# A change to a kernel

A Trainium2 kernel in Tile for eight cores. Each change is traced through the code before it is run; then its result is given, and at the end why.

## The inputs

From the reference program:

~~~python
kernel_name = 'mk_adj_resnorm_d4_adj_r2_e2d566'
~~~

The reference program's inputs, by name, type and shape, before any split over the cores:

~~~text
x: bfloat16 [4096, 128]
adj: bfloat16 [4096, 4096]
L0_gnn_W_in: bfloat16 [128, 128]
L0_gnn_W_out: bfloat16 [128, 128]
L1_gnn_t: bfloat16 [1]
L1_gnn_alpha: bfloat16 [1]
L1_gnn_W: bfloat16 [128, 128]
L1_gnn_b: bfloat16 [128]
L2_gnn_W0: bfloat16 [3, 128, 128]
L2_gnn_b0: bfloat16 [128]
L2_gnn_W1: bfloat16 [3, 128, 128]
L2_gnn_b1: bfloat16 [128]
L3_gnn_beta1: bfloat16 [1]
L3_gnn_beta2: bfloat16 [1]
~~~

## The kernel

This version passes the check below.

~~~python
import heapq
from concourse import mybir
import concourse.bass as bass
from concourse.masks import make_identity
F32 = mybir.dt.float32
BF = mybir.dt.bfloat16
OP = mybir.AluOpType
ACT = mybir.ActivationFunctionType
AX = mybir.AxisListType
NC = 8
N = 4096
R = N // NC
H = 128
NT = R // 128
EPS = 1e-5
SHIFT = 20.0
BETA_MAX = 18.0
PIECE = 0.53
LAND = {2: 1.8, 3: 2.6}
def input_shard_spec():
    return {"adj": (("core_a", "core_b", "hbm"), None)}
def kernel(tc, ins, outs):
    nc = tc.nc
    with tc.sbuf_pool(name="persist", bufs=1) as sb, tc.sbuf_pool(name="work", bufs=4) as wk, \
            tc.psum_pool(name="psum", bufs=1) as ps:
        _body(tc, nc, ins, outs, sb, wk, ps)
class Line:
    def __init__(self):
        self.now, self.n, self.heap = 0.0, 0, []
    def add(self, gen, after=0.0):
        self.n += 1
        heapq.heappush(self.heap, (self.now + after, self.n, gen))
    def run(self):
        while self.heap:
            self.now, _, gen = heapq.heappop(self.heap)
            try:
                self.add(gen, next(gen))
            except StopIteration:
                pass
def _body(tc, nc, ins, outs, sb, wk, ps):
    ps2 = tc.psum_pool(name="psum_small", bufs=1)
    psq = ps2.__enter__()
    adj, x = ins["adj"], ins["x"]
    ve, ac, pe, gp = nc.vector, nc.scalar, nc.tensor, nc.gpsimd
    def acc(name, dt=F32, w=512):
        return ps.tile([128, w], dt, name=name, tag="acc", bufs=4)
    def pq_(name, dt=F32, w=512):
        return psq.tile([128, w], dt, name=name, tag="pq", bufs=3)
    def tp_(name, dt=BF, w=512):
        return psq.tile([128, w], dt, name=name, tag="tp", bufs=1)
    A = [sb.tile([128, NT, R], BF, name=f"A{c}") for c in range(NC)]
    AT = sb.tile([128, NT, NC, R], BF, name="AT")
    X0 = sb.tile([128, NC, NT, H], BF, name="X0")
    xo = sb.tile([128, NT, H], BF, name="xo")
    ident = sb.tile([128, 128], BF, name="ident")
    make_identity(nc, ident[:])
    for c in range(NC):
        if c == 1:
            pid = nc.sync.partition_id()
            nc.sync.dma_start(out=xo[:], in_=x[bass.ds(pid * R, R), :].rearrange("(p t) f -> p t f", t=NT))
        if c == 0:
            for u in range(0, NT, 2):
                nc.sync.dma_start(out=A[0][:, u:u + 2, :],
                                  in_=adj[:, 0:R].rearrange("(p t) j -> p t j", t=NT)[:, u:u + 2, :])
            continue
        if c == NC - 2:
            nc.sync.dma_start(out=X0[:], in_=x.rearrange("(c p t) f -> p c t f", c=NC, t=NT))
        nc.sync.dma_start(out=A[c][:],
                          in_=adj[:, c * R:(c + 1) * R].rearrange("(p t) j -> p t j", t=NT))
    def wload(name, ap):
        w = sb.tile([128, H], BF, name=name)
        nc.sync.dma_start(out=w[:], in_=ap)
        return w
    Win = wload("Win", ins["L0_gnn_W_in"][:, :])
    Wout = wload("Wout", ins["L0_gnn_W_out"][:, :])
    W1n = wload("W1n", ins["L1_gnn_W"][:, :])
    sc = sb.tile([128, 3], BF, name="sc")
    for i, nm in enumerate(["L1_gnn_alpha", "L3_gnn_beta1", "L3_gnn_beta2"]):
        nc.sync.dma_start(out=sc[:, i:i + 1], in_=ins[nm][:].unsqueeze(0).to_broadcast([128, 1]))
    b1bc = wload("b1bc", ins["L1_gnn_b"][:].unsqueeze(0).to_broadcast([128, H]))
    Wc = [[wload(f"Wc{l}{k}", ins[f"L2_gnn_W{l}"][k, :, :]) for k in range(3)] for l in range(2)]
    cb = []
    for l in range(2):
        t = sb.tile([1, H], BF, name=f"cb{l}")
        nc.sync.dma_start(out=t[:], in_=ins[f"L2_gnn_b{l}"][:].unsqueeze(0))
        cb.append(t)
    onesrow = sb.tile([1, 128], BF, name="onesrow")
    ve.memset(onesrow[:], 1.0)
    mhalf = sb.tile([128, 2], F32, name="mhalf")
    gp.memset(mhalf[:], -0.5)
    def gbuf(name):
        return [sb.tile([128, NC, 258], BF, name=f"{name}{q}") for q in range(NT)]
    ga, gb_, gc = (gbuf(n) for n in ("ga", "gb", "gc"))
    G1, G2, GT, GH, GT2 = ([g[:, :, 0:H] for g in l] for l in (ga, gb_, gc, ga, gb_))
    GA = [[g[:] for g in l] for l in (gc, ga)]
    FO = [g[:, :, 0:2 * H].rearrange("p c (t f) -> p c t f", t=2) for g in gb_[:2]]
    PA = sb.tile([128, NC, R + 8], BF, name="PA")
    RA = sb.tile([128, NC, R + 8], BF, name="RA")
    nsem = 1 + 4 * 8
    with tc.collective(replica_groups=[list(range(NC))],
                       shared_outs=[g[:] for g in ga + gb_ + gc + [RA]], sems=nsem) as cc:
        semi = iter(cc.sems)
        link = [cc, semi]
        line = Line()
        arrive = {}
        def send(dst, src, key=None):
            if key is not None:
                arrive[key] = line.now + LAND[len(key[0])]
            cc, semi = link
            s = next(semi)
            inc = cc.remote_dma_broadcast_einops(dst, src, remote_sem=s, repeat="R p f -> S p R f")
            cc.wait_inc(s, inc, acquire=[dst])
        rs = sb.tile([128, NT, NC], F32, name="rs")
        with tc.manual_schedule(engines={mybir.EngineType.PE, mybir.EngineType.DVE, mybir.EngineType.Activation}):
            warm = acc("warm")
            for _ in range(16):
                pe.matmul(warm[:, 0:128], lhsT=ident[:], rhs=ident[:], start=True, stop=True)
            yps = {}
            def l0_mm(it, c):
                if it not in yps:
                    yps[it] = acc(f"yp{it}")
                for q in range(NT):
                    pe.matmul(yps[it][:, 0:128], lhsT=X0[:, c, q, :], rhs=AT[:, q, c, it * 128:(it + 1) * 128],
                              start=(q, c) == (0, 0), stop=(q, c) == (NT - 1, NC - 1))
            for c in range(NC):
                if c == NC - 1:
                    for k in range(NC - 1):
                        l0_mm(0, k)
                pts = [(tp_ if t == 3 else pq_)(f"pt{c}_{t}", BF) for t in range(NT)]
                if c == 0:
                    for t in range(NT):
                        for it in range(2):
                            pe.transpose(pts[t][:, it * 128:(it + 1) * 128], A[c][:, it, t:R:NT], ident[:])
                for t in range(NT):
                    pt = pts[t]
                    for it in range(2 if c == 0 else 0, NT):
                        pe.transpose(pt[:, it * 128:(it + 1) * 128], A[c][:, it, t:R:NT], ident[:])
                    csl = PA[:, c, R + 2 * t:R + 2 * t + 2].bitcast(F32)
                    if t % 2:
                        ac.activation(AT[:, t, c, :], pt[:], ACT.Copy, accum_out=csl)
                    else:
                        ve.tensor_scalar(AT[:, t, c, :], pt[:], 1.0, None, op0=OP.mult, op1=OP.add, accum_out=csl)
                pp = acc(f"pp{c}")
                for it in range(NT):
                    pe.matmul(pp[:], lhsT=xo[:, it, :], rhs=A[c][:, it, :], start=it == 0, stop=it == NT - 1)
                ac.activation(PA[:, c, 0:R], pp[:], ACT.Copy)
                for t in range(NT):
                    junk = wk.tile([128, R], BF, name="junk", bufs=2)
                    ve.tensor_scalar(junk[:], A[c][:, t, :], 1.0, None, op0=OP.mult, op1=OP.add,
                                     accum_out=rs[:, t, c:c + 1])
        s = next(semi)
        inc = cc.remote_dma_broadcast_einops(RA[:], PA[:], remote_sem=s, rearrange="R p S f -> S p R f")
        cc.wait_inc(s, inc, acquire=[RA[:]])
        scf = sb.tile([128, 3], F32, name="scf")
        ve.tensor_copy(out=scf[:], in_=sc[:])
        alpha = scf[:, 0:1]
        om_alpha = sb.tile([128, 1], F32, name="om_alpha")
        ve.tensor_scalar(om_alpha[:], alpha, -1.0, 1.0, op0=OP.mult, op1=OP.add)
        deg = sb.tile([128, NT], F32, name="deg")
        ve.tensor_reduce(deg[:], rs[:], axis=AX.X, op=OP.add)
        def guarded_recip(dst, d, cmp, tag):
            z = wk.tile([128, NT], F32, name=f"z{tag}")
            ve.tensor_scalar(z[:], d, 0.0, None, op0=cmp)
            u = wk.tile([128, NT], F32, name=f"u{tag}")
            if cmp == OP.is_le:
                ve.scalar_tensor_tensor(u[:], d, 0.0, z[:], op0=OP.max, op1=OP.add)
            else:
                ve.tensor_tensor(u[:], d, z[:], op=OP.add)
            ve.reciprocal(dst, u[:])
            return z
        rrow = sb.tile([128, NT], F32, name="rrow")
        guarded_recip(rrow[:], deg[:], OP.is_le, "r")
        inv1 = sb.tile([128, NT], F32, name="inv1")
        od = sb.tile([128, NT], F32, name="od")
        ve.tensor_scalar(od[:], deg[:], alpha, om_alpha[:], op0=OP.mult, op1=OP.add)
        z1 = guarded_recip(inv1[:], od[:], OP.is_equal, "o")
        ve.tensor_scalar(z1[:], z1[:], -1.0, 1.0, op0=OP.mult, op1=OP.add)
        ve.tensor_tensor(inv1[:], inv1[:], z1[:], op=OP.mult)
        cdeg = sb.tile([128, NT], F32, name="cdeg")
        ve.tensor_reduce(cdeg[:], RA[:, :, R:R + 8].bitcast(F32).rearrange("p r t -> p t r"), axis=AX.X, op=OP.add)
        rcol = sb.tile([128, NT], F32, name="rcol")
        guarded_recip(rcol[:], cdeg[:], OP.is_le, "c")
        def ln_stats(v, mv):
            st = wk.tile([128, 6], F32, name="st")
            ve.bn_stats(st[:], v)
            yield 0.33
            ve.bn_aggr(mv, st[:])
            yield 0.2
        def layernorm(v, dst):
            mv = wk.tile([128, 2], F32, name="mv")
            yield from ln_stats(v, mv[:])
            va = wk.tile([128, 1], F32, name="va")
            ve.tensor_scalar(va[:], mv[:, 1:2], EPS, None, op0=OP.add)
            yield 0.2
            rstd = wk.tile([128, 1], F32, name="rstd")
            gp.tensor_tensor(rstd[:], va[:], mhalf[:, 0:1], op=OP.pow)
            yield 0.7
            ve.tensor_scalar(dst, v, mv[:, 0:1], rstd[:], op0=OP.subtract, op1=OP.mult)
            yield 0.3
        def transposed(dst, src, scale=None, bank=None):
            p = tp_("tp", BF, 128)[:, 0:128] if bank is None else bank[:, 256:320].bitcast(BF)
            pe.transpose(p, src, ident[:])
            if scale is None:
                ac.activation(dst, p, ACT.Copy)
            else:
                ac.activation(dst, p, ACT.Copy, scale=scale)
        X1 = sb.tile([128, NT, H], BF, name="X1")
        X1T = sb.tile([128, NT, 128], BF, name="X1T")
        W1T = sb.tile([128, H], BF, name="W1T")
        def l0_main():
            for it in range(NT):
                for c in range(NC - 1 if it == 0 else 0, NC):
                    l0_mm(it, c)
                    yield PIECE / 2
                line.add(l0_tail(it, yps[it]), 0.15)
            yield from main()
        def l0_tail(it, yp):
            yT = wk.tile([128, 128], BF, name="yT")
            ac.activation(yT[:], yp[:, 0:128], ACT.Copy)
            yield 0.5
            p1 = pq_("p1")
            pe.matmul(p1[:, 0:128], lhsT=yT[:], rhs=Win[:], start=True, stop=True)
            yield 0.3
            v = wk.tile([128, H], F32, name="v0")
            ve.scalar_tensor_tensor(v[:], p1[:, 0:128], rrow[:, it:it + 1], xo[:, it, :], op0=OP.mult, op1=OP.add)
            while line.now < 4.0:
                yield 0.2
            p2 = pq_("p2")
            for r in range(NC):
                pe.matmul(p2[:, 0:128], lhsT=RA[:, r, it:R:NT], rhs=Wout[:], start=r == 0, stop=r == NC - 1)
            yield 0.7
            v2 = wk.tile([128, H], F32, name="v2")
            ve.scalar_tensor_tensor(v2[:], p2[:, 0:128], rcol[:, it:it + 1], v[:], op0=OP.mult, op1=OP.add)
            yield 0.3
            yield from layernorm(v2[:], X1[:, it, :])
            send(G1[it], X1[:, it, :], ("G1", it))
            transposed(X1T[:, it, :], X1[:, it, :], om_alpha[:])
        transposed(W1T[:], W1n[:])
        def prod(G, key, tag, feat_major, emit, pre=None):
            p = [acc(f"{tag}{it}") for it in range(NT)]
            todo = {it: list(range(NT)) for it in range(NT)}
            pq = {}
            while todo:
                pick = [(it, q) for it in todo for q in todo[it] if line.now >= arrive.get((key, q), 1e9)]
                if not pick:
                    yield 0.05
                    continue
                it, q = pick[0]
                first, last = len(todo[it]) == NT, len(todo[it]) == 1
                todo[it].remove(q)
                if last and pre:
                    pq[it] = pq_("pq")[:, 0:128]
                    pre(it, pq[it])
                for c in range(NC):
                    a = AT[:, q, c, it * 128:(it + 1) * 128]
                    g = G[q][:, c, :]
                    pe.matmul(p[it][:, 0:128], lhsT=g if feat_major else a, rhs=a if feat_major else g,
                              start=first and c == 0, stop=last and c == NC - 1)
                    if c % 4 == 3:
                        yield PIECE / 2
                if last:
                    del todo[it]
                    line.add(emit(it, p[it], pq.get(it)), 0.18)
        X2 = sb.tile([128, NT, H], BF, name="X2")
        X2T = sb.tile([128, NT, 128], BF, name="X2T")
        def pre1(it, pq):
            pe.matmul(pq, lhsT=X1T[:, it, :], rhs=W1T[:], start=True, stop=False)
        def emit1(it, p, pq):
            y = wk.tile([128, 128], BF, name="y1")
            ve.tensor_scalar(y[:], p[:, 0:128], alpha, None, op0=OP.mult)
            yield 0.33
            pe.matmul(pq, lhsT=y[:], rhs=W1T[:], start=False, stop=True)
            yield 0.26
            v = wk.tile([128, H], F32, name="v0")
            ve.scalar_tensor_tensor(v[:], pq, inv1[:, it:it + 1], b1bc[:], op0=OP.mult, op1=OP.add)
            yield 0.33
            v2 = wk.tile([128, H], F32, name="v2")
            ve.scalar_tensor_tensor(v2[:], v[:], 0.0, X1[:, it, :], op0=OP.max, op1=OP.add)
            yield 0.33
            yield from layernorm(v2[:], X2[:, it, :])
            send(G2[it], X2[:, it, :], ("G2", it))
            yield 0.2
            transposed(X2T[:, it, :], X2[:, it, :])
        Hh = sb.tile([128, NT, H], BF, name="Hh")
        HhT = sb.tile([128, NT, 128], BF, name="HhT")
        def cheb(l, Gin, kin, Gt, kt, xT, tail):
            T1 = sb.tile([128, NT, H], BF, name=f"T1_{l}")
            T1T = sb.tile([128, NT, 128], BF, name=f"T1T_{l}")
            def emit_a(it, p, _):
                ve.tensor_copy(out=T1[:, it, :], in_=p[:, 0:128])
                yield 0.25
                send(Gt[it], T1[:, it, :], (kt, it))
                yield 0.2
                transposed(T1T[:, it, :], T1[:, it, :])
            def pre_b(it, pq):
                pe.matmul(pq, lhsT=onesrow[:], rhs=cb[l][:], start=True, stop=False)
                pe.matmul(pq, lhsT=xT[:, it, :], rhs=Wc[l][0][:], start=False, stop=False)
                pe.matmul(pq, lhsT=T1T[:, it, :], rhs=Wc[l][1][:], start=False, stop=False)
            def emit_b(it, p, pq):
                t2 = wk.tile([128, 128], BF, name="t2")
                ve.scalar_tensor_tensor(t2[:], p[:, 0:128], 2.0, xT[:, it, :], op0=OP.mult, op1=OP.subtract)
                yield 0.33
                pe.matmul(pq, lhsT=t2[:], rhs=Wc[l][2][:], start=False, stop=True)
                yield 0.26
                m = wk.tile([128, H], F32, name="em")
                ac.activation(m[:], pq, ACT.Relu, scale=-1.0)
                yield 0.3
                e = wk.tile([128, H], F32, name="ee")
                ac.activation(e[:], m[:], ACT.Exp, scale=-1.0)
                yield 0.01
                yield from tail(it, pq, e, p)
            yield from prod(Gin, kin, f"ca{l}_", False, emit_a)
            yield from prod(Gt, kt, f"cb{l}_", True, emit_b, pre_b)
        def tail_h(it, pq, e, p):
            r = wk.tile([128, H], F32, name="er")
            ve.tensor_scalar(r[:], pq, 0.0, -1.0, op0=OP.max, op1=OP.add)
            yield 0.41
            ve.tensor_tensor(Hh[:, it, :], e[:], r[:], op=OP.add)
            yield 0.25
            send(GH[it], Hh[:, it, :], ("GH", it))
            yield 0.2
            transposed(HhT[:, it, :], Hh[:, it, :])
        XN = [sb.tile([128, NT, 258], BF, name=f"XN{l}") for l in range(2)]
        XB = [sb.tile([128, NT, 128], BF, name=f"XB{l}") for l in range(2)]
        epsrow = sb.tile([128, 2], F32, name="epsrow")
        gp.memset(epsrow[:, 0:1], 0.0)
        gp.memset(epsrow[:, 1:2], EPS)
        bh = sb.tile([128, 1], F32, name="bh")
        ve.tensor_scalar(bh[:], scf[:, 1:2], float(H) ** -0.5, None, op0=OP.mult)
        for l in range(2):
            gp.memset(XN[l][:, :, 256:258], 1.0)
        mine = {}
        def attn_send(l, it, xn, bank):
            p = bank[:, 256:320].bitcast(BF)
            pe.transpose(p, xn, ident[:])
            yield 0.25
            ac.activation(XN[l][:, it, 0:128], p, ACT.Copy, scale=float(H) ** -0.5 if l == 0 else 1.0)
            yield 0.3
            send(GA[l][it], XN[l][:, it, :], (f"GA{l}", it))
            if l == 0:
                ac.activation(XB[l][:, it, :], p, ACT.Copy, scale=bh[:])
            else:
                ve.tensor_scalar(XB[l][:, it, :], XN[l][:, it, 0:128], scf[:, 2:3], None, op0=OP.mult)
            mine[l, it] = line.now + 0.3
        def tail_x3(it, pq, e, p):
            r = wk.tile([128, H], F32, name="er")
            ve.scalar_tensor_tensor(r[:], pq, 0.0, X2[:, it, :], op0=OP.max, op1=OP.add)
            yield 0.41
            v = wk.tile([128, H], F32, name="v2")
            ve.tensor_tensor(v[:], r[:], e[:], op=OP.add)
            yield 0.33
            mv = wk.tile([128, 2], F32, name="mv")
            yield from ln_stats(v[:], mv[:])
            ab = wk.tile([128, 2], F32, name="ab")
            ve.scalar_tensor_tensor(ab[:], mv[:, 1:2].to_broadcast([128, 2]), 1e-24 * EPS / H, epsrow[:],
                                    op0=OP.max, op1=OP.add)
            yield 0.2
            rs2 = wk.tile([128, 2], F32, name="rs2")
            gp.tensor_tensor(rs2[:], ab[:], mhalf[:], op=OP.pow)
            yield 0.85
            xn = wk.tile([128, H], BF, name="xn")
            ve.tensor_scalar(xn[:], v[:], mv[:, 0:1], rs2[:, 0:1], op0=OP.subtract, op1=OP.mult)
            nb = wk.tile([128, 1], F32, name="nb")
            ve.tensor_scalar(nb[:], mv[:, 0:1], rs2[:, 1:2], -1.0, op0=OP.mult, op1=OP.mult)
            yield 0.25
            ac.activation(XN[0][:, it, 128:256], v[:], ACT.Identity, bias=nb[:], scale=rs2[:, 1:2])
            yield 0.05
            yield from attn_send(0, it, xn[:], p)
        def masks():
            for g in range(NC):
                q, c = g // 2, 4 * (g % 2)
                for u in range(0, 4, 2):
                    ve.tensor_scalar(A[g][:, u:u + 2, :], AT[:, q, c + u:c + u + 2, :], 0.0, 1e-30,
                                     op0=OP.is_gt, op1=OP.max)
                    yield 1.1
        def main():
            yield from prod(G1, "G1", "a1_", True, emit1, pre1)
            line.add(masks(), 2.0)
            yield from cheb(0, G2, "G2", GT, "T1", X2T, tail_h)
            yield from cheb(1, GH, "GH", GT2, "T2", HhT, tail_x3)
            yield from attn((tail_a, tail_b))
        X4 = sb.tile([128, NT, H], BF, name="X4")
        scores = {}
        def score_bank():
            if not scores:
                ps2.__exit__(None, None, None)
                scores["ctx"] = tc.psum_pool(name="psum_scores", bufs=1, reuse_waits="tile")
                scores["pool"] = scores["ctx"].__enter__()
            return scores["pool"]
        def attn(tails):
            po, Ps, done = {}, {}, {}
            groups = [(0, h, g) for h in range(2) for g in range(NC)]
            groups += [(1, 0, g) for g in range(4)] + [(1, 1, 0), (1, 1, 1)] + [(1, 0, g) for g in range(4, 8)]
            groups += [(1, 1, g) for g in range(2, 8)]
            act_free = 0.0
            def score(n):
                l, h, g = groups[n]
                q, c = g // 2, 4 * (g % 2)
                s_ = score_bank().tile([128, 4, 256], F32, name="s", tag="s", bufs=2)
                for k in range(4):
                    pe.matmul(s_[:, k, :], lhsT=GA[l][q][:, c + k, 0:128], rhs=XB[l][:, 2 * h:2 * h + 2, :],
                              start=True, stop=True)
                return s_
            def soft(n, s_):
                l, h, g = groups[n]
                e = wk.tile([128, 4, 256], BF, name="e", bufs=3)
                P = wk.tile([128, 4, 256], BF, name="P", bufs=4)
                parts = 2 if n >= len(groups) - 2 else 1
                for u in range(parts):
                    k = slice(4 // parts * u, 4 // parts * (u + 1))
                    ac.activation(e[:, k, :], s_[:, k, :], ACT.Exp, bias=-SHIFT)
                    yield 1.05 / parts
                    if u == 0 and parts == 2:
                        continue
                    for w in range(parts):
                        k = slice(4 // parts * w, 4 // parts * (w + 1))
                        ve.tensor_tensor(P[:, k, :], e[:, k, :], A[g][:, k, 256 * h:256 * (h + 1)], op=OP.min)
                yield 0.65 / parts
                Ps[n] = P
            def pv(n):
                l, h, g = groups[n]
                q, c = g // 2, 4 * (g % 2)
                if g == 0:
                    po[l, h] = [acc(f"po{l}_{2 * h + u}") for u in range(2)]
                for u in range(2):
                    for k in range(4):
                        pe.matmul(po[l, h][u][:, 0:129], lhsT=Ps[n][:, k, 128 * u:128 * (u + 1)],
                                  rhs=GA[l][q][:, c + k, 128:257], start=g == 0 and k == 0, stop=g == 7 and k == 3)
            def may_score(n):
                l, h, g = groups[n]
                need = [mine.get((l, 2 * h + u), 1e9) for u in range(2)] + [arrive.get((f"GA{l}", g // 2), 1e9)]
                return line.now >= max(need + [done.get(n - 2, 0.0)])
            ns = nv = 0
            while nv < len(groups):
                if ns < len(groups) and ns - nv < 4 and may_score(ns):
                    s_ = score(ns)
                    begin = max(act_free, line.now + 0.7)
                    act_free = begin + 1.02
                    done[ns] = act_free
                    line.add(soft(ns, s_), begin - line.now)
                    ns += 1
                    yield PIECE
                elif nv in Ps:
                    pv(nv)
                    l, h, g = groups[nv]
                    nv += 1
                    yield PIECE
                    if g == NC - 1:
                        for u in range(2):
                            line.add(finish(l, 2 * h + u, po[l, h][u], tails[l]), 0.15 + 0.1 * u)
                else:
                    yield 0.05
        def finish(l, it, p, tail):
            rz = wk.tile([128, 1], F32, name="rz")
            ve.reciprocal(rz[:], p[:, 128:129])
            yield 0.2
            yield from tail(it, p, rz[:])
        def tail_a(it, p, rz):
            dst = XN[1][:, it, 128:256]
            y = wk.tile([128, H], F32, name="ya")
            ve.tensor_scalar(y[:], p[:, 0:128], rz, None, op0=OP.mult)
            yield 0.39
            ve.scalar_tensor_tensor(dst, y[:], 0.3, y[:], op0=OP.mult, op1=OP.max)
            yield 0.3
            sq = wk.tile([128, H], F32, name="sq")
            ss = wk.tile([128, 1], F32, name="ss")
            ac.activation(sq[:], dst, ACT.Square, accum_out=ss[:])
            yield 0.5
            ve.tensor_scalar(ss[:], ss[:], 1e-24, None, op0=OP.max)
            yield 0.2
            rn = wk.tile([128, 1], F32, name="rn")
            gp.tensor_tensor(rn[:], ss[:], mhalf[:, 0:1], op=OP.pow)
            yield 0.7
            xn = wk.tile([128, H], BF, name="xn")
            ve.tensor_scalar(xn[:], dst, rn[:], None, op0=OP.mult)
            yield 0.25
            yield from attn_send(1, it, xn[:], p)
        def tail_b(it, p, rz):
            h = wk.tile([128, H], F32, name="v0")
            y = wk.tile([128, H], F32, name="ya")
            if it == 3:
                ac.activation(y[:], p[:, 0:128], ACT.Copy, scale=rz)
            else:
                ve.tensor_scalar(y[:], p[:, 0:128], rz, None, op0=OP.mult)
            yield 0.25
            ve.scalar_tensor_tensor(h[:], y[:], 0.3, y[:], op0=OP.mult, op1=OP.max)
            yield 0.25
            v2 = wk.tile([128, H], F32, name="v2")
            ve.tensor_tensor(v2[:], h[:], XN[0][:, it, 128:256], op=OP.add)
            yield 0.25
            yield from layernorm(v2[:], X4[:, it, :])
            h, u = divmod(it, 2)
            send(FO[h][:, :, u, :], X4[:, it, :])
            if u == 1:
                nc.sync.dma_start(
                    out=outs[0].rearrange("(c p t) f -> p c t f", c=NC, t=NT)[:, :, 2 * h:2 * h + 2, :], in_=FO[h])
        E = mybir.EngineType
        with tc.manual_schedule(engines={E.PE, E.DVE, E.Activation, E.Pool}):
            line.add(l0_main())
            line.run()
        pss, ps3 = scores["pool"], scores["ctx"]
        big = sb.tile([1, 2], F32, name="big")
        ve.tensor_scalar(big[:], scf[0:1, 1:3], -1.0, None, op0=OP.mult)
        ve.tensor_tensor(big[:], big[:], scf[0:1, 1:3], op=OP.max)
        ve.tensor_tensor(big[:, 0:1], big[:, 0:1], big[:, 1:2], op=OP.max)
        flag = sb.tile([1, 1], mybir.dt.int32, name="flag")
        ve.tensor_scalar(flag[:], big[:, 0:1], BETA_MAX, None, op0=OP.is_gt)
    def row_max_attn(l, tail):
        S = AT[:, 0:2].rearrange("p q c i -> p (q c i)").bitcast(F32)
        P = X0[:].rearrange("p c t f -> p (c t f)")
        for it in range(NT):
            for g in range(NC):
                q, c = g // 2, 4 * (g % 2)
                s_ = acc("rs")
                pe.matmul(s_[:], lhsT=XN[l][:, it, 0:128], rhs=GA[l][q][:, c:c + 4, 0:128], start=True, stop=True)
                mt = pss.tile([128, 4, 128], BF, name="mt", tag="s", bufs=2)
                for k in range(4):
                    pe.transpose(mt[:, k, :], A[g][:, k, it * 128:(it + 1) * 128], ident[:])
                sg = S[:, g * R:(g + 1) * R]
                m = wk.tile([128, R], F32, name="P", bufs=4)
                ve.tensor_scalar(m[:], mt[:].rearrange("p k i -> p (k i)"), 0.5, None, op0=OP.is_gt)
                ve.scalar_tensor_tensor(sg, s_[:], scf[:, 1 + l:2 + l], m[:], op0=OP.mult, op1=OP.mult)
                ve.tensor_scalar(m[:], m[:], 1e9, -1e9, op0=OP.mult, op1=OP.add)
                ve.tensor_tensor(sg, sg, m[:], op=OP.add)
            nmx = wk.tile([128, 1], F32, name="ss")
            ve.tensor_reduce(nmx[:], S, axis=AX.X, op=OP.max)
            ve.tensor_scalar(nmx[:], nmx[:], -1.0, None, op0=OP.mult)
            ac.activation(P, S, ACT.Exp, bias=nmx[:])
            po = acc("rpo")
            for g in range(NC):
                q, c = g // 2, 4 * (g % 2)
                pt = pss.tile([128, R], BF, name="rpt", tag="s", bufs=2)
                for k in range(4):
                    j = g * R + k * 128
                    pe.transpose(pt[:, k * 128:(k + 1) * 128], P[:, j:j + 128], ident[:])
                ve.tensor_copy(out=PA[:, g, 0:R], in_=pt[:])
                for k in range(4):
                    pe.matmul(po[:, 0:129], lhsT=PA[:, g, k * 128:(k + 1) * 128], rhs=GA[l][q][:, c + k, 128:257],
                              start=g == 0 and k == 0, stop=g == 7 and k == 3)
            rz = wk.tile([128, 1], F32, name="rz")
            ve.reciprocal(rz[:], po[:, 128:129])
            for _ in tail(it, po, rz[:]):
                pass
    redo = nc.values_load(flag[0:1, 0:1], min_val=0, max_val=1)
    with tc.If(redo > 0):
        with tc.collective(replica_groups=[list(range(NC))], shared_outs=[g[:] for g in ga + gb_[:2]], sems=8) as cc2:
            link[:] = [cc2, iter(cc2.sems)]
            row_max_attn(0, tail_a)
            row_max_attn(1, tail_b)
    ps3.__exit__(None, None, None)
~~~

## The check

Each version is built for the chip and then run in the instruction-level simulator with its race detector on. The run must end, and the outputs must be finite and agree with the reference within bounds. A version can fail by a data race, a semaphore race, a deadlock, NaN or inf, wrong values, a read of memory that it has not written, or a refusal by the build. The simulator fills memory that was never written with NaN and refuses most reads of bytes that still belong to an earlier tile. Tile gives a tile its slot at its first write; tiles of one tag take their slots in the order in which the code first writes them, while other ready work may be reordered; a deadlock over slots is found when the kernel is built. The race detector takes semaphore waits and drains, with what follows from them, as order. Queue order serves between TensorE's matmuls and transposes, except in the row-tile case below; on another engine it does not order a compute instruction's write after an earlier compute instruction's read, whatever the distance. It also counts as data races, when nothing orders them, two engines on one PSUM bank and 32-partition quadrant, reads included; two matmuls from different row tiles of one tiling mode into one bank and quadrant; and two Pool instructions in which different Q7 cores both read or both write the same 16 partitions, the cores being counted from each operand's start partition. A wait on an engine's compute instruction covers its earlier compute instructions. Most reads of SBUF or PSUM bytes last written under another tensor's name are refused, padding included.

## Change 1, to the kernel above

~~~diff
--- before.py
+++ after.py
@@ -54,19 +54,22 @@
     xo = sb.tile([128, NT, H], BF, name="xo")
     ident = sb.tile([128, 128], BF, name="ident")
     make_identity(nc, ident[:])
+    identf = sb.tile([128, 128], F32, name="identf")
+    nc.vector.tensor_copy(out=identf[:], in_=ident[:])
+    def load_x(c, n):
+        nc.sync.dma_start(out=X0[:, c:c + n], in_=x.rearrange("(c p t) f -> p c t f", c=NC, t=NT)[:, c:c + n])
     for c in range(NC):
-        if c == 1:
+        rows = adj[:, c * R:(c + 1) * R].rearrange("(p t) j -> p t j", t=NT)
+        if c == 0:
+            for u in range(NT):
+                nc.sync.dma_start(out=A[0][:, u, :], in_=rows[:, u, :])
             pid = nc.sync.partition_id()
             nc.sync.dma_start(out=xo[:], in_=x[bass.ds(pid * R, R), :].rearrange("(p t) f -> p t f", t=NT))
-        if c == 0:
-            for u in range(0, NT, 2):
-                nc.sync.dma_start(out=A[0][:, u:u + 2, :],
-                                  in_=adj[:, 0:R].rearrange("(p t) j -> p t j", t=NT)[:, u:u + 2, :])
-            continue
-        if c == NC - 2:
-            nc.sync.dma_start(out=X0[:], in_=x.rearrange("(c p t) f -> p c t f", c=NC, t=NT))
-        nc.sync.dma_start(out=A[c][:],
-                          in_=adj[:, c * R:(c + 1) * R].rearrange("(p t) j -> p t j", t=NT))
+        else:
+            nc.sync.dma_start(out=A[c][:], in_=rows)
+        if c < 4:
+            load_x(c, 1)
+    load_x(4, 4)
     def wload(name, ap):
         w = sb.tile([128, H], BF, name=name)
         nc.sync.dma_start(out=w[:], in_=ap)
@@ -123,26 +126,27 @@
                     pe.matmul(yps[it][:, 0:128], lhsT=X0[:, c, q, :], rhs=AT[:, q, c, it * 128:(it + 1) * 128],
                               start=(q, c) == (0, 0), stop=(q, c) == (NT - 1, NC - 1))
             for c in range(NC):
-                if c == NC - 1:
-                    for k in range(NC - 1):
-                        l0_mm(0, k)
-                pts = [(tp_ if t == 3 else pq_)(f"pt{c}_{t}", BF) for t in range(NT)]
-                if c == 0:
-                    for t in range(NT):
-                        for it in range(2):
-                            pe.transpose(pts[t][:, it * 128:(it + 1) * 128], A[c][:, it, t:R:NT], ident[:])
-                for t in range(NT):
-                    pt = pts[t]
-                    for it in range(2 if c == 0 else 0, NT):
-                        pe.transpose(pt[:, it * 128:(it + 1) * 128], A[c][:, it, t:R:NT], ident[:])
-                    csl = PA[:, c, R + 2 * t:R + 2 * t + 2].bitcast(F32)
-                    if t % 2:
-                        ac.activation(AT[:, t, c, :], pt[:], ACT.Copy, accum_out=csl)
-                    else:
-                        ve.tensor_scalar(AT[:, t, c, :], pt[:], 1.0, None, op0=OP.mult, op1=OP.add, accum_out=csl)
-                pp = acc(f"pp{c}")
+                A32 = A[c][:].rearrange("p t j -> p (t j)").bitcast(F32).rearrange("p (t u) -> p t u", t=NT)
+                pts = [pq_(f"pt{c}_{u}") for u in range(2)]
+                for it in range(NT):
+                    for u in range(2):
+                        pe.transpose(pts[u][:, it * 128:(it + 1) * 128], A32[:, it, u:R // 2:2], identf[:])
+                for u in range(2):
+                    pairs = pts[u][:].bitcast(BF).rearrange("p (i two) -> p i two", two=2)
+                    for v in range(2):
+                        t = 2 * u + v
+                        csl = PA[:, c, R + 2 * t:R + 2 * t + 2].bitcast(F32)
+                        if u:
+                            ac.activation(AT[:, t, c, :], pairs[:, :, v], ACT.Copy, accum_out=csl)
+                        else:
+                            ve.tensor_scalar(AT[:, t, c, :], pairs[:, :, v], 1.0, None, op0=OP.mult, op1=OP.add,
+                                             accum_out=csl)
+                pp = tp_(f"pp{c}", F32)
                 for it in range(NT):
                     pe.matmul(pp[:], lhsT=xo[:, it, :], rhs=A[c][:, it, :], start=it == 0, stop=it == NT - 1)
+                if 1 <= c <= 4:
+                    for it in range(NT):
+                        l0_mm(it, c - 1)
                 ac.activation(PA[:, c, 0:R], pp[:], ACT.Copy)
                 for t in range(NT):
                     junk = wk.tile([128, R], BF, name="junk", bufs=2)
@@ -209,7 +213,7 @@
         W1T = sb.tile([128, H], BF, name="W1T")
         def l0_main():
             for it in range(NT):
-                for c in range(NC - 1 if it == 0 else 0, NC):
+                for c in range(4, NC):
                     l0_mm(it, c)
                     yield PIECE / 2
                 line.add(l0_tail(it, yps[it]), 0.15)
@@ -223,7 +227,7 @@
             yield 0.3
             v = wk.tile([128, H], F32, name="v0")
             ve.scalar_tensor_tensor(v[:], p1[:, 0:128], rrow[:, it:it + 1], xo[:, it, :], op0=OP.mult, op1=OP.add)
-            while line.now < 4.0:
+            while line.now < 4.6:
                 yield 0.2
             p2 = pq_("p2")
             for r in range(NC):
~~~

### Trace

1. Hunks in order.
 - (a) New SBUF tile `identf`, 128×128 F32, copied from `ident` on VectorE.
 - (b) `load_x` splits the X0 load into c = 0, 1, 2, 3 and the block 4..7. A[0] loads in four pieces, and xo loads right after A[0].
 - (c) The preamble transposes fp32 pairs from `A32` into two `pq` tiles per c. The AT evacuations read the PSUM pairs as bf16. `pp` moves from tag `acc` to tag `tp`. `l0_mm(it, c - 1)` runs for c = 1..4 and all four `it`.
 - (d) `l0_main` runs c = 4..7 for every `it`.
 - (e) The gate in `l0_tail` moves from 4.0 to 4.6.

2. Hunk (a). Who writes `identf` before PE reads it? `nc.vector.tensor_copy(out=identf[:], in_=ident[:])` fills all 128×128 elements, and `make_identity` fills `ident` first. Both are tracked tiles, so their order follows from the dependencies. It is 512 bytes per partition, a small growth.

3. Hunk (b). Is every part of X0 written? `load_x(c, 1)` under `c < 4` covers 0, 1, 2 and 3, and `load_x(4, 4)` covers 4..7, so all eight blocks are written. For A[0], u = 0..3 covers all four rows. `xo` still loads once, from pid·512. Complete.

4. Hunk (c), indices. `A32` is [128, 4, 256] in fp32. `A32[:, it, u:R // 2:2]` takes words u + 2i for i = 0..127. Word u + 2i holds bf16 columns 2u + 4i and 2u + 4i + 1.
 - For u = 0 these are t = 0 and t = 1; for u = 1 they are t = 2 and t = 3.
 - `pairs[:, :, v]` with `t = 2 * u + v` picks the same columns 4i + t as the old `t:R:NT`.
 - The low half comes first, matching v = 0. Output columns it·128..it·128+127 are unchanged, so AT receives the same matrix.

5. Does an fp32 transpose keep a bf16 pair's bits, for example high half 0 and low half 0x3F80, a subnormal? The Trainium skill's PSUM page says transposes write the input dtype uncast, so the bits should survive. In, out and identity are all F32. The later bf16 read begins 2 bytes into a word for v = 1. The same page measured such reads as right on VectorE and ScalarE, and both outputs go to SBUF.

6. Banks. `pts[u]` is 512 F32, 2 KiB, one bank. VectorE reads only `pts[0]` and ScalarE only `pts[1]`, so no two readers meet on one bank. `pp` in `tp` is also 2 KiB and has one slot. PE for c + 1 waits for the ScalarE copy of c, which is emitted earlier.

7. Tag `acc` in the preamble. `warm` holds one slot, and yp0..yp3 are first written at c = 1. yp3 takes warm's slot, whose matmuls are already emitted. No `pp` competes any more. Four tiles in four slots fit.

8. Accumulation. For each `it` the order is c = 0..3 in the preamble, then 4..7 in `l0_main`. `start` falls on (0, 0), `stop` on (3, 7), and each yp has its own bank. The sums are complete.

9. Hunk (d), timing on `Line`. Both the work before each tail and the gate changed, so emission order must be run by hand. `PIECE / 2` is 0.265, and each `it` now has four trips, 1.06 in total.
 - `line.add(l0_tail(...), 0.15)` happens at 1.06, 2.12, 3.18 and 4.24.
 - The tails begin at 1.21, 2.27, 3.33 and 4.39.
 - Before the change, `it` = 0 had one trip and the others eight, so tails began at 0.415, 2.535, 4.655 and 6.775.

10. How many `pq` tiles are live at once, with `bufs=3`? Each tail writes `p1` 0.5 after its beginning and emits the read `v` 0.3 later. It then loops in steps of 0.2 until 4.6, writes `p2`, and emits the read `v2` 0.7 later.
 - tail 0: p1 at 1.71, v at 2.01, loop ends at 4.61. p2 at 4.61, v2 at 5.31.
 - tail 1: p1 at 2.77, v at 3.07, loop ends at 4.67. p2 at 4.67, v2 at 5.37.
 - tail 2: p1 at 3.83, v at 4.13, loop ends at 4.73. p2 at 4.73, v2 at 5.43.
 - tail 3: p1 at 4.89, v at 5.19, no loop. p2 at 5.19.

 The first three p1 tiles have been read by 4.13. From 4.73 the three slots hold p2 of tails 0, 1 and 2. None of their reads is emitted before 5.31. At 4.89 tail 3 writes a fourth tile of the tag.

11. Does the wait resolve at run time, since a later emission alone need not block? The block is `tc.manual_schedule(engines={E.PE, E.DVE, E.Activation, E.Pool})`, so PE and DVE keep emission order.
 - PE: `pe.matmul(p1[:, 0:128], lhsT=yT[:], ...)` of tail 3 needs a slot, and the earliest release is tail 0's read of `p2`.
 - That read is `ve.scalar_tensor_tensor(v2[:], p2[:, 0:128], ...)`, emitted at 5.31.
 - DVE: ahead of it stands tail 3's `ve.scalar_tensor_tensor(v[:], p1[:, 0:128], ...)`, emitted at 5.19, which needs that very p1.

 So p1 of tail 3 waits for v2 of tail 0, which queues behind v of tail 3, which waits for p1. VectorE is strict FIFO by the TensorE page of the Trainium skill, so nothing overtakes. The cycle closes.

12. Can another choice of slot or rounding avoid it? All three slots are held, whichever slot each tile got. The nearest times are 4.73 against 4.89, and 5.19 against 5.31, far beyond rounding. As a comparison of the counts, the old times gave p2 at 4.015 and 4.135 with reads at 4.715 and 4.835, and the next p1 at 5.155. At most two were live, so the old order had no such cycle.

13. Remaining place: `RA` gates p2 by a remote semaphore; its wait is unchanged, and does not enter the cycle.

14. Weighing. The new transpose path, loads, banks and sums hold up. The shorter trips in `l0_main` with the 4.6 gate bunch three p2 tiles before the fourth p1, in a tag with three slots and a fixed engine order. That cycle is certain and is found when slots are assigned at build, before any simulated run. The forecast is a deadlock.

Verdict before the run: it deadlocks (chance of passing: 4 in 100).

### Result

The version deadlocked.

~~~text
concourse.bass_interp.DeadlockException: Deadlock detected!
Tile p1_676 (needed by I-677, InstMatmult from kernel.py::226) is waiting for a slot of tag 'pq' of pool 'psum_small' (bufs=3); all of that tag's slots are held by p2_649, p2_658, p2_667.
If the tiles on a line above must be live at the same time, raise bufs= for their tag or give some of them another tag.
Core 0, ins I-679, InstTensorScalarPtr from kernel.py::229 deadlocked waiting for instruction I-677, InstMatmult from kernel.py::226 to complete in instruction I-679
Core 0, ins I-681, InstMatmult from kernel.py::234 deadlocked waiting for instruction I-677, InstMatmult from kernel.py::226 to start in instruction I-681
Core 0, ins I-682, InstMatmult from kernel.py::234 deadlocked waiting for instruction I-677, InstMatmult from kernel.py::226 to start in instruction I-682
Core 0, ins I-682, InstMatmult from kernel.py::234 deadlocked waiting for instruction I-681, InstMatmult from kernel.py::234 to start in instruction I-682
Core 0, ins I-683, InstMatmult from kernel.py::234 deadlocked waiting for instruction I-682, InstMatmult from kernel.py::234 to start in instruction I-683
Core 0, ins I-685, InstMatmult from kernel.py::234 deadlocked waiting for instruction I-677, InstMatmult from concourse/kernels
~~~

## Trying a fix

Steps 10 and 11 found it: p1_676 is tail 3's p1; p2_649, p2_658 and p2_667 belong to tails 0 to 2; I-679 is the blocked v. The faulty line is the 4.6 gate: at 4.0, those p2 tiles are read by 4.83, before p1 at 4.89.

~~~diff
--- before.py
+++ after.py
@@ -228,5 +228,5 @@
             v = wk.tile([128, H], F32, name="v0")
             ve.scalar_tensor_tensor(v[:], p1[:, 0:128], rrow[:, it:it + 1], xo[:, it, :], op0=OP.mult, op1=OP.add)
-            while line.now < 4.6:
+            while line.now < 4.0:
                 yield 0.2
             p2 = pq_("p2")
~~~

Tails 0 to 2 emit p2 at 4.01, 4.07 and 4.13 and its reads at 4.71, 4.77 and 4.83. At 4.13, p1 of tail 2 is read just before p2 is written, so three slots suffice. Tail 3 starts p1 at 4.89, a margin of 0.06. No PSUM is added, and waiting longer for RA closes no cycle. The fp32 transposes of bf16 pairs, with subnormal words, and the shifted later emissions remain the risks. Chance of passing: 80 in 100.

The patched version passed the check.

The run confirms that gate 4.0 removes the slot cycle and that no second fault shows in the check; the patched version was not run on a chip. It cures the fault for the check. It gives up hunk (e): the `p2` matmuls of tails 0 to 2 are emitted 0.6 earlier in `Line` time than with the 4.6 gate. With either gate they stand ahead of tail 3's `p1` on TensorE. The margin of 0.06 named above is to the last `p2` read; one released slot is enough for tail 3's `p1`, and tail 0's read at 4.71 comes 0.18 before it. The other hunks stay, and passed only together.

## Why change 1 failed

The rule is that a tile may wait for a slot only if the last access to some tile that holds one can still run ahead of the waiting tile's own write and reader. It comes from `bufs=3` and the emission order inside `manual_schedule`.

In the first kernel, spacing protected the same lines: the later trips were long, and gate 4.0 let both early `p2` reads go out before the next `p1`. The fault needs both edits: by the same arithmetic, the old trips with gate 4.6 would leave only two `p2` tiles live at 5.155, though that pairing was not run.

On a chip. The build stops while the instructions are being ordered, so no program exists and nothing reaches a chip.

The trace in hindsight. Steps 9 to 11 decided it and hold: the emission times, the three held slots, and the VectorE read queued behind the blocked one.

Step 11 rested on `manual_schedule` keeping emission order, whose definition is not printed. The message fits it for TensorE, with I-681 waiting for I-677 to start, but the order of first writes within tag `pq` asks for that wait too; for VectorE, the place of the `v2` read behind I-679 comes from the emission times. The patched version, which changes nothing but the gate and passes, fits that account.

The failing run reached no simulation, so of steps 2 to 8 it settled nothing that needs a simulated run. The patched version keeps the fp32 transposes, the split loads and the `pp` tag, and supports them in the simulator only. What keeps it free of the cycle is that tail 0's `p2` read, at 4.71, is emitted 0.48 in `Line` time before tail 3's `v`, at 5.19.

To carry over. When a change alters the trip counts or gate times that set emission order under a manual schedule, recompute when each tile of a shared tag is written and when its releasing read is emitted. Check that no new tile is requested while every slot's release is queued behind that tile's own reader.
